# A change to a kernel

A Trainium2 kernel in raw Bass. Each change is traced through the code before it is run; then its result is given, and at the end why.

## The inputs

The reference program's inputs, by name, type and shape:

~~~text
L0_attn_x: float32 [1, 2048, 512]
L0_attn_W_DQ: float32 [128, 512]
L0_attn_W_UQ: float32 [2048, 128]
L0_attn_W_QR: float32 [1024, 128]
L0_attn_W_DKV: float32 [128, 512]
L0_attn_W_UK: float32 [2048, 128]
L0_attn_W_UV: float32 [2048, 128]
L0_attn_W_KR: float32 [64, 512]
L0_attn_W_O: float32 [512, 2048]
L0_ffn_weight: float32 [512, 512]
L0_ffn_lora_A: float32 [8, 16, 512]
L0_ffn_lora_B: float32 [8, 512, 16]
L0_ffn_router_w: float32 [8, 512]
~~~

## The kernel

This version passes the check below. Parts that the changes do not touch are left out, as marked.

~~~python
from contextlib import ExitStack
import concourse.bass as bass
from concourse import mybir
from concourse.alu_op_type import AluOpType as ALU
ACT = mybir.ActivationFunctionType
AX = mybir.AxisListType
F32 = mybir.dt.float32
F32R = mybir.dt.float32r
P = 128
SEQ = 2048
DIM = 512
KC = DIM // P
TILES = SEQ // P
HEADS = 16
LAT = 128
ROT = 64
HALF = ROT // 2
# ... lines 18 to 21 left out
QK_SCALE = (P + ROT) ** -0.5
# ... lines 23 to 25 left out
GROUP = 4
# ... lines 27 to 33 left out
C_KR = C_Q + LAT
C_ALL = C_KR + 2 * ROT
SMALL = C_Q - C_A
COUPLES = TILES // 2
CT = 2 * P
UNITS = 2 * COUPLES
UHEADS = HEADS // 2
# ... lines 41 to 47 stand in the diff
        eng.wait_ge(sem, count)
def raw(ap):
    return ap.bitcast(F32)
class Persistent:
    def __init__(self, nc, ctx):
        def sb(name, shape, dt):
            return ctx.enter_context(nc.sbuf_tensor(name, shape, dt))
        self.cos = sb("cos", [P, SEQ + CT], F32)
        self.sin = sb("sin", [P, SEQ + CT], F32)
# ... lines 57 to 60 left out
        self.cq_h = sb("cq_h", [P, SEQ + CT], F32R)
        self.cq_l = sb("cq_l", [P, SEQ + CT], F32R)
        self.causal = sb("causal", [P, CT], F32)
        self.ones = sb("ones", [P, 32], F32)
class Top:
    def __init__(self, nc, ctx):
        self.head_rows = ctx.enter_context(nc.sbuf_tensor("head_rows", [P, HQ], F32, side="right"))
        self.sums = ctx.enter_context(nc.sbuf_tensor("sums", [P, 512], F32, side="right"))
        with ExitStack() as lent:
            self.q_h, self.q_l, self.rot_hh, self.rot_l0 = (
                lent.enter_context(nc.sbuf_tensor(name, [P, HQ], F32R, side="right"))
                for name in ("q_h0", "q_l0", "rot_hh0", "rot_l0"))
# ... lines 73 to 75 left out
def prepare(nc, keep, x, w_all, w_uq, w_uk, w_qr, lora_b, cos, sin, keys, values, linear, turned_out):
    ctx = ExitStack()
    with ctx:
        def sb(name, shape, dt=F32):
            return ctx.enter_context(nc.sbuf_tensor(name, shape, dt))
        def ps(name, shape):
            return ctx.enter_context(nc.psum_tensor(name, shape, F32))
        def sem(name):
            return ctx.enter_context(nc.semaphore(name))
        x_all = sb("x_all", [P, TILES, DIM])
        w_stage = sb("w_stage", [P, KC, C_ALL])
        w_h = sb("w_h", [P, KC, C_ALL], F32R)
        w_l = sb("w_l", [P, KC, C_ALL], F32R)
        xn = sb("xn", [P, GROUP, DIM])
        y = sb("y", [P, GROUP, DIM])
        qr_stage = sb("qr_stage", [P, 2 * GT])
        b_stage = sb("b_stage", [P, DIM])
        b_h = sb("b_h", [P, DIM], F32R)
# ... lines 94 to 100 stand in the diff
        turn_l = sb("turn_l", [P, GROUP, P], F32R)
        weighted = sb("weighted", [P, GROUP, ER])
        rot_a = sb("rot_a", [P, GT])
        rot_b = sb("rot_b", [P, GT])
        ident = sb("ident", [P, P])
        prod = [[w_stage[:, 2 * n + m // 2, (m % 2) * 512:(m % 2 + 1) * 512] for m in range(4)] for n in range(2)]
        rot_f = [x_all[:, 8 + 2 * n:10 + 2 * n, :] for n in range(2)]
# ... lines 108 to 152 left out
        rope_s = sem("rope_s")
        r_scored = sem("r_scored")
        r_read = sem("r_read")
        r_added = sem("r_added")
        r_high, r_low = sem("r_high"), sem("r_low")
        turned_stored = sem("turned_stored")
        keys_out, values_out, y_out = sem("keys_out"), sem("values_out"), sem("y_out")
        uq = x_all[:, 2 * GROUP:3 * GROUP, :].rearrange("p a n -> p (a n)")
        uk = x_all[:, 3 * GROUP:4 * GROUP, :].rearrange("p a n -> p (a n)")
# ... lines 162 to 168 stand in the diff
            def load_x(g, signal):
                sp.dma_start(x_all[:, g * GROUP:(g + 1) * GROUP, :],
                             x[g * GT:(g + 1) * GT, :].rearrange("(a p) n -> p a n", p=P)).then_inc(signal, 16)
            for a in range(GROUP):
                sp.dma_start(x_all[:, a, :], x[a * P:(a + 1) * P, :]).then_inc(x_first[a], 16)
            for c in range(KC):
# ... lines 175 to 186 left out
            def store_rows(g):
                sp.wait_ge(work_used, WORK * g + GROUP)
                sp.dma_start(values[bass.ds(g * GROUP, GROUP), :, :].rearrange("a p n -> p a n"),
                             raw(value_out[:, :, :])).then_inc(values_out, 16)
                sp.wait_ge(rope_s, ROPE * (g + 1))
                out = keys[bass.ds(g * GROUP, GROUP), :, :]
# ... lines 193 to 200 stand in the diff
                sp.dma_start(linear[bass.ds(g * GROUP, GROUP), :, :].rearrange("a p n -> p a n"),
                             y[:, :, :]).then_inc(y_out, 16)
            store_rows(GROUPS - 1)
            for n in range(2):
                sp.wait_ge(r_low, n + 1)
                sp.dma_start(turned_out[n].rearrange("w p n -> p w n"),
                             raw(rot_hl[n]).rearrange("p w e n -> p w (e n)")).then_inc(turned_stored, 16)
# ... lines 208 to 212 left out
            sp.wait_ge(keys_out, 16 * KEY_STORES * GROUPS)
            sp.wait_ge(values_out, 16 * GROUPS)
            sp.wait_ge(y_out, 16 * (GROUPS - 1 + GROUP))
        @block.gpsimd
        def _(pool):
# ... lines 218 to 222 left out
            for t in (keep.cos, keep.sin, raw(keep.cq_h[:, :]), raw(keep.cq_l[:, :])):
                nc.gpsimd.memset(t[:, SEQ:SEQ + CT], 0.0).then_inc(constants, 1)
# ... lines 225 to 227 left out
            nc.gpsimd.affine_select(out=keep.causal[:, :], in_=keep.causal[:, :], compare_op=ALU.is_ge, fill=0.0,
                                    base=0, pattern=[[1, CT]], channel_multiplier=-1).then_inc(constants, 1)
            nc.gpsimd.memset(keep.ones[:, :], 1.0).then_inc(constants, 1)
        CONSTANTS = 1 + EXPERTS + 4 + 3
        @block.tensor
        def _(pe):
            def absorb():
                pe.wait_ge(uqk_in, 32)
                for h in range(HEADS):
                    mm = pe.matmul(base_ps[:, h // 4, (h % 4) * P:(h % 4 + 1) * P], uq[:, h * P:(h + 1) * P],
                                   uk[:, h * P:(h + 1) * P], start=True, stop=True)
                    if h % 8 == 7:
                        mm.then_inc(absorbed, 1)
            pe.wait_ge(constants, CONSTANTS)
            def turn_x(a, n):
                pe.wait_ge(norm_done, n + a + 1)
                since(pe, turn_used, n + a - 1)
                for c in range(KC):
                    mm = pe.transpose(turn_ps[:, a % 2, c * P:(c + 1) * P], xn[:, a, c * P:(c + 1) * P], ident[:, :])
                mm.then_inc(turned, 1)
            for a in range(GROUP):
                turn_x(a, 0)
            def rotary(n, banks):
                for m in range(4):
                    w, out = slice((4 * n + m) * P, (4 * n + m + 1) * P), banks[:, m // 2, (m % 2) * CT:(m % 2 + 1) * CT]
                    pe.matmul(out, keep.qr_h[:, w], keep.cq_h[:, 0:CT], start=True, stop=False)
                    pe.matmul(out, keep.qr_h[:, w], keep.cq_l[:, 0:CT], start=False, stop=False)
                    mm = pe.matmul(out, keep.qr_l[:, w], keep.cq_h[:, 0:CT], start=False, stop=True)
                mm.then_inc(r_scored, 1)
            def group(g, first=False, last=False):
                for a in range(GROUP):
                    pe.wait_ge(turn_used, GROUP * g + a + 1)
                    since(pe, work_used, WORK * g + (a - 1 if a else 0))
                    n = 0
                    for c in range(KC):
                        if first and a == 0:
                            pe.wait_ge(w_low, c + 1)
                        for xs, ws in ((xt_h, w_h), (xt_l, w_h), (xt_h, w_l)):
                            mm = pe.matmul(work_ps[:, a % 2, 0:SMALL], xs[:, c, a * P:(a + 1) * P],
                                           ws[:, c, C_A:C_Q], start=(n == 0), stop=(n == 3 * KC - 1))
                            n += 1
                    mm.then_inc(worked, 1)
                for k, col in enumerate((C_KV, C_Q, C_KR)):
                    pe.wait_ge(work_used, WORK * g + GROUP + k - 1)
                    n = 0
                    for c in range(KC):
                        for ws, xs in ((w_h, xt_h), (w_l, xt_h), (w_h, xt_l)):
                            mm = pe.matmul(work_ps[:, (GROUP + k) % 2, :], ws[:, c, col:col + P], xs[:, c, :],
                                           start=(n == 0), stop=(n == 3 * KC - 1))
                            n += 1
                    mm.then_inc(worked, 1)
                    if first and k == 0:
                        absorb()
                if first:
                    pe.wait_ge(absorb_split, 2)
                since(pe, y_done, GROUP * g)
                if last:
# ... lines 285 to 287 left out
                for a in range(GROUP):
                    if last and a == 2:
                        pe.wait_ge(r_read, 8)
                    if a == GROUP - 1:
                        pe.wait_ge(weighted_done, g + 1)
                        pe.wait_ge(work_used, WORK * g + GROUP + 2)
                        for b in range(GROUP):
                            mm = pe.transpose(work_ps[:, 1, b * P:(b + 1) * P], weighted[:, b, :], ident[:, :])
                        mm.then_inc(lora_turned, 1)
                    n = 0
                    for c in range(KC):
                        for xs, ws in ((xt_h, w_h), (xt_l, w_h), (xt_h, w_l)):
                            mm = pe.matmul(base_ps[:, a, :], xs[:, c, a * P:(a + 1) * P], ws[:, c, 0:DIM],
                                           start=(n == 0), stop=False)
                            n += 1
                mm.then_inc(based, 1)
                if not last:
# ... lines 305 to 307 left out
                if first:
# ... lines 309 to 314 left out
                if not last:
                    for a in range(2, GROUP):
                        turn_x(a, GROUP * (g + 1))
            group(0, first=True)
            with pe.Fori(1, GROUPS - 1) as g:
                group(g)
            group(GROUPS - 1, last=True)
        @block.scalar
        def _(act):
            def deviations(g):
                act.wait_ge(var_done, g + 1)
                since(act, rstd_done, g)
# ... lines 327 to 343 left out
            def group(g, first=False, last=False):
                since(act, values_out, 16 * g)
# ... lines 346 to 348 left out
                since(act, keys_out, 16 * KEY_STORES * g)
                act.wait_ge(worked, WORK * g + GROUP + 1)
                nc.scalar.copy(key_out[:, :, 0:P],
# ... lines 352 to 354 left out
                if first:
                    for half in range(2):
                        act.wait_ge(absorbed, half + 1)
                        nc.scalar.copy(keep.absorb_h[:, half * HW:(half + 1) * HW],
# ... lines 359 to 361 left out
                if first:
# ... lines 363 to 366 left out
                if not last:
                    deviations(g + 1)
                if last:
# ... lines 370 to 374 left out
                if not last:
# ... lines 376 to 378 left out
                since(act, y_out, 16 * g)
# ... lines 380 to 382 left out
            group(0, first=True)
            with act.Fori(1, GROUPS - 1) as g:
                group(g)
            group(GROUPS - 1, last=True)
        @block.vector
        def _(dve):
            tiles_seen = dve.alloc_register("tiles_seen")
            dve.reg_mov(tiles_seen, GROUP)
            def statistics(g, first=False):
                for a in range(GROUP):
                    if first:
# ... lines 394 to 410 left out
            def turn_x(a, n):
                dve.wait_ge(turn_high, n + a + 1)
                cols = slice(a * P, (a + 1) * P)
# ... lines 414 to 418 left out
            statistics(0, first=True)
# ... lines 420 to 428 left out
            def group(g, first=False, last=False):
                for a in range(GROUP):
                    dve.wait_ge(work_high, (WORK - 1) * g + a + 1)
                    nc.vector.tensor_copy(small[:, a, :], work_ps[:, a % 2, 0:ER + EXPERTS])
                    nc.vector.tensor_tensor(value_out[:, a, P:SV], work_ps[:, a % 2, C_KV - C_A:SMALL],
                                            value_out[:, a, 0:P], ALU.subtract).then_inc(work_used, 1)
                dve.wait_ge(work_high, (WORK - 1) * g + GROUP + 1)
                nc.vector.tensor_tensor(key_out[:, :, P:2 * P], work_ps[:, 0, :].rearrange("p (a t) -> p a t", a=GROUP),
                                        key_out[:, :, 0:P], ALU.subtract).then_inc(work_used, 1)
# ... lines 438 to 441 left out
                expo, best, second, rest = rt[1:]
# ... lines 443 to 454 left out
                then(nc.vector.scalar_tensor_tensor(out=rest[:, :, :], in0=best[:, :, :], scalar=-3.0e38, in1=logits,
                                                    op0=ALU.mult, op1=ALU.add))
                then(nc.vector.tensor_reduce(r1[:, :], rest[:, :, :], AX.X, ALU.max))
                then(nc.vector.tensor_tensor(second[:, :, :], rest[:, :, :], most, ALU.is_equal))
                then(nc.vector.tensor_tensor(rest[:, :, :], second[:, :, :], ranks, ALU.mult))
                then(nc.vector.tensor_reduce(r1[:, :], rest[:, :, :], AX.X, ALU.max))
                then(nc.vector.tensor_tensor(second[:, :, :], rest[:, :, :], most, ALU.is_equal))
                then(nc.vector.tensor_tensor(rest[:, :, :], best[:, :, :], second[:, :, :], ALU.add))
                dve.wait_ge(router_e, g + 1)
                then(nc.vector.tensor_tensor(rest[:, :, :], rest[:, :, :], expo[:, :, :], ALU.mult))
                then(nc.vector.tensor_reduce(r1[:, :], rest[:, :, :], AX.X, ALU.add))
                then(nc.vector.reciprocal(r1[:, :], r1[:, :]))
                nc.vector.scalar_tensor_tensor(out=rw[:, :, :], in0=rest[:, :, :], scalar=LORA_SCALE, in1=most,
# ... lines 468 to 475 left out
                if first:
                    for half in range(2):
                        dve.wait_ge(absorb_high, half + 1)
                        cols = slice(half * HW, (half + 1) * HW)
# ... lines 480 to 484 left out
                if first:
                    dve.wait_ge(rest_in, 48)
                dve.wait_ge(worked, WORK * g + WORK)
                nc.vector.tensor_tensor(rot_a[0:ROT, :], work_ps[0:ROT, 0, :], keep.cos[0:ROT, bass.ds(g * GT, GT)],
                                        ALU.mult).then_inc(rope_s, 1)
                nc.vector.tensor_tensor(rot_b[0:ROT, :], work_ps[ROT:P, 0, :], keep.sin[ROT:P, bass.ds(g * GT, GT)],
                                        ALU.mult).then_inc(work_used, 1)
                dve.wait_ge(work_used, WORK * (g + 1))
                nc.vector.tensor_tensor(rot_a[0:HALF, :], rot_a[0:HALF, :], rot_b[0:HALF, :],
                                        ALU.subtract).then_inc(rope_s, 1)
                nc.vector.tensor_tensor(rot_a[HALF:ROT, :], rot_a[HALF:ROT, :], rot_b[HALF:ROT, :],
# ... lines 496 to 504 stand in the diff
                    nc.vector.tensor_tensor(b_l[:, :], b_stage[:, :], b_h[:, :], ALU.subtract).then_inc(rest_low, 1)
                    dve.wait_ge(rest_high, 2)
                    nc.vector.tensor_tensor(keep.qr_l[:, :], qr_stage[:, :], keep.qr_h[:, :], ALU.subtract).then_inc(rest_low, 1)
                    dve.wait_ge(x_next, 16)
                if not last:
                    if not first:
# ... lines 511 to 515 left out
                if last:
# ... lines 517 to 524 left out
                if last:
                    low_queries(1)
                if not last:
                    for a in range(GROUP):
                        turn_x(a, GROUP * (g + 1))
            def turn_queries(n, banks):
                dve.wait_ge(r_scored, n + 1)
                cos, sin = (w[:, 0:CT].unsqueeze(1).to_broadcast([P, 2, CT]) for w in (keep.cos, keep.sin))
                even, odd = (banks[:, eo, :].rearrange("p (g t) -> p g t", g=2) for eo in range(2))
                for out, rows, angle in zip(prod[n], (even, odd, even, odd), (cos, sin, sin, cos)):
                    nc.vector.tensor_tensor(out.rearrange("p (g t) -> p g t", g=2), rows, angle, ALU.mult).then_inc(r_read, 1)
# ... lines 536 to 543 left out
            group(0, first=True)
            with dve.Fori(1, GROUPS - 1) as g:
                group(g)
            group(GROUPS - 1, last=True)
FULL, CORNER, LATE = range(3)
class Unit:
    def __init__(self, couple, par, added):
        self.couple, self.par = couple, par
        self.added = added
        self.n = 2 * couple + par
        last = isinstance(couple, int) and couple == COUPLES - 1
        self.has_next = not (last and par == 1)
        self.has_second = not last
        self.next_couple = couple + par
def sweep(eng, pair):
    def two(t, unit, k, prev):
        pair(t, unit, k, 0, FULL, prev)
        pair(t + 1, unit, k + 1, 1, FULL, FULL)
    def units(m, before, added, prev):
        for par in range(2):
            unit = Unit(m, par, added + par * (4 * m + 2))
            t = before + par * (2 * m + 2)
            pair(t, unit, 2 * m, 0, CORNER, prev)
            pair(t + 1, unit, 2 * m + 1, 1, LATE, CORNER)
            prev = LATE
            if not (isinstance(m, int) and m == 0):
                two(t + 2, unit, 0, LATE)
                prev = FULL
                if not (isinstance(m, int) and m == 1):
                    with eng.Fori(1, m) as n:
                        two(t + 2 + 2 * n, unit, 2 * n, FULL)
    units(0, 0, 0, None)
    units(1, 4, 4, LATE)
    done, adds = eng.alloc_register("pairs_done"), eng.alloc_register("adds_done")
    eng.reg_mov(done, 12)
    eng.reg_mov(adds, 16)
    with eng.Fori(2, COUPLES - 1) as m:
        units(m, eng.snap(done, min_val=12, max_val=PAIRS), eng.snap(adds, min_val=16, max_val=2 * PAIRS), FULL)
        eng.reg_add(done, done, 4 * m + 4)
        eng.reg_add(adds, adds, 8 * m + 4)
    before = PAIRS - 4 * COUPLES
# ... lines 585 to 591 stand in the diff
        def sb(name, shape, dt=F32):
            return ctx.enter_context(nc.sbuf_tensor(name, shape, dt))
        def sem(name):
            return ctx.enter_context(nc.semaphore(name))
        key_slot = [sb(f"key_slot{n}", [P, SK], F32R) for n in range(2)]
        value_slot = [sb(f"value_slot{n}", [P, SV], F32R) for n in range(2)]
        q_h = [top.q_h, sb("q_h1", [P, HQ], F32R)]
        q_l = [top.q_l, sb("q_l1", [P, HQ], F32R)]
        rot_hh = [top.rot_hh, sb("rot_hh1", [P, HQ], F32R)]
        rot_l0 = [top.rot_l0, sb("rot_l01", [P, HQ], F32R)]
        prob = [sb(f"prob{n}", [P, HW]) for n in range(2)]
        prob_h = [sb(f"prob_h{n}", [P, HW], F32R) for n in range(2)]
        prob_l = [sb(f"prob_l{n}", [P, HW], F32R) for n in range(2)]
# ... lines 605 to 609 left out
        early_sums = sb("early_sums", [EARLY * UHEADS, CT])
        score_ps = ctx.enter_context(nc.psum_tensor("score_ps", [P, 2, HW], F32))
        out_ps = ctx.enter_context(nc.psum_tensor("out_ps", [P, 4, 512], F32))
        zeroed = sem("zeroed")
        keys_in, values_in = sem("keys_in"), sem("values_in")
        scored = sem("scored")
        exp_done = sem("exp_done")
        bounded = sem("bounded")
        clipped = sem("clipped")
        high_done = sem("high_done")
        begun = sem("begun")
        summed = sem("summed")
# ... lines 622 to 627 stand in the diff
        r_scored = sem("r_scored")
        r_read = sem("r_read")
        r_step = sem("r_step")
        passed = sem("passed")
        scattered = sem("scattered")
        first_scattered = sem("first_scattered")
        summed_up = sem("summed_up")
        sums_read = sem("sums_read")
        weights_in = sem("weights_in")
        early_in, inverted, inverses_out = sem("early_in"), sem("inverted"), sem("inverses_out")
        heads_stored, sums_stored = sem("heads_stored"), sem("sums_stored")
# ... lines 639 to 649 stand in the diff
            def pair(t, unit, k, slot, kind, prev):
                loaded = 16 * t
                if not isinstance(t, int):
                    sp.reg_mov(loads_before, loaded)
                    loaded = sp.snap(loads_before, min_val=0, max_val=16 * PAIRS)
                since(sp, scored, 2 * (t - 1))
                since(sp, keys_in, loaded)
                sp.dma_start(raw(key_slot[slot][:, :]), one_of(keys, k)).then_inc(keys_in, 16)
                since(sp, weighed, 2 * (t - 1))
                since(sp, values_in, loaded)
                sp.dma_start(raw(value_slot[slot][:, :]), one_of(values, k)).then_inc(values_in, 16)
            sweep(sp, pair)
            sp.wait_ge(heads_stored, 16 * (UNITS - 1))
            sp.wait_ge(sums_stored, 16 * (UNITS - 1))
            sp.wait_ge(weights_in, 32)
            sp.wait_ge(inverses_out, 16)
# ... lines 666 to 672 stand in the diff
                pool.wait_ge(sums_read, n + 1)
                pool.dma_start(one_of(sums_out, n).rearrange("(q g) t -> q (g t)", g=2),
                               sums[0:P:32, :]).then_inc(sums_stored, 16)
            queries = pool.alloc_register("queries")
            pool.reg_mov(queries, 3)
            def during(n, par, first=False, has_next=True, has_second=True):
                if has_next:
                    since(pool, passed, 16 * n)
# ... lines 681 to 683 left out
                if not first:
                    store(n - 1)
                if has_second:
                    pool.wait_ge(r_step, 4 * n + 4)
                    pool.dma_start(turned[bass.ds(n + 2, 1), :, :, :].rearrange("a w p n -> p (a w) n"),
                                   raw(rot_hl[:, :, :, :]).rearrange("p w e n -> p w (e n)")).then_inc(passed, 16)
            during(0, 0, first=True)
# ... lines 691 to 694 left out
            during(UNITS - 2, 0, has_second=False)
            pool.wait_ge(sums_stored, 16 * EARLY)
            pool.dma_start(early_sums[:, :], sums_out[0:EARLY].rearrange("u h t -> (u h) t")).then_inc(early_in, 16)
            pool.wait_ge(scored, 2 * (PAIRS - 2 * COUPLES) + 1)
            pool.dma_start(top.wo[:, :, :], w_o).then_inc(weights_in, 16)
            during(UNITS - 1, 1, has_next=False, has_second=False)
# ... lines 701 to 704 left out
        @block.tensor
        def _(pe):
            def latent(couple, heads, half):
                tokens = bass.ds(couple * CT, CT)
                for h in range(HH):
                    head = heads * UHEADS + half * HH + h
                    w, out = slice(head * P, (head + 1) * P), score_ps[:, half, h * CT:(h + 1) * CT]
                    pe.matmul(out, keep.absorb_h[:, w], keep.cq_h[:, tokens], start=True, stop=False)
                    pe.matmul(out, keep.absorb_h[:, w], keep.cq_l[:, tokens], start=False, stop=False)
                    mm = pe.matmul(out, keep.absorb_l[:, w], keep.cq_h[:, tokens], start=False, stop=True)
                mm.then_inc(q_scored, 1)
            def rotary(couple, heads):
                tokens = bass.ds(couple * CT, CT)
                for n in range(4):
                    w = slice((4 * heads + n) * P, (4 * heads + n + 1) * P)
                    out = out_ps[:, 2 + n // 2, (n % 2) * CT:(n % 2 + 1) * CT]
                    pe.matmul(out, keep.qr_h[:, w], keep.cq_h[:, tokens], start=True, stop=False)
                    pe.matmul(out, keep.qr_h[:, w], keep.cq_l[:, tokens], start=False, stop=False)
                    mm = pe.matmul(out, keep.qr_l[:, w], keep.cq_h[:, tokens], start=False, stop=True)
                mm.then_inc(r_scored, 1)
            def sum_up(par, bank):
                for q in range(4):
                    mm = pe.matmul(bank[q * 32:(q + 1) * 32, :], keep.ones[:, :],
# ... lines 728 to 734 stand in the diff
                        return heads[:, half * HH:(half + 1) * HH, P:CT]
                    return buffer[:, half * HW + c * 512:half * HW + (c + 1) * 512]
                for c in range(1 if kind == LATE else 2):
                    out = score_ps[:, half, c * 512:(c + 1) * 512]
# ... lines 739 to 747 stand in the diff
                first = kind == CORNER
                for c in range(2):
                    if turned_before is not None:
                        pe.wait_ge(r_read, 4 * turned_before + 2 * c + 2)
                    out = out_ps[:, 2 * half + c, :]
                    cols = slice(c * 512, (c + 1) * 512)
                    p_h, p_l = prob_h[half][:, cols], prob_l[half][:, cols]
                    if kind == LATE:
                        out = out.rearrange("p (h t) -> p h t", t=CT)[:, :, P:CT]
# ... lines 757 to 768 stand in the diff
                    since(pe, scattered, 16 * SPREADS * n)
                if kind == LATE and unit.has_next:
                    pe.wait_ge(q_split, 2 * n + 3)
                since(pe, exp_done, 2 * t - 1)
                scores(0, par, slot, kind)
                if prev in (LATE, FULL):
                    pe.wait_ge(values_in, 16 * t)
                    weigh(t - 1, 0, 1 - slot, prev, kind == CORNER)
                if kind == LATE and unit.has_next:
                    pe.wait_ge(q_split, 2 * n + 4)
                since(pe, exp_done, 2 * t)
                scores(1, par, slot, kind)
                if prev is not None:
                    if prev == CORNER:
                        since(pe, out_read, 2 * n)
                    weigh(t - 1, 1, 1 - slot, prev, kind == CORNER, n if prev == CORNER and unit.has_second else None)
                if kind == CORNER:
                    if prev is not None:
                        pe.wait_ge(summed, unit.added)
                        pe.wait_ge(out_read, 2 * n - 1)
                        sum_up(1 - par, out_ps[:, 0, :])
                    if unit.has_next:
                        for half in range(2):
                            pe.wait_ge(exp_done, 2 * t + 1 + half)
                            latent(unit.next_couple, 1 - par, half)
                    pe.wait_ge(values_in, 16 * (t + 1))
                    since(pe, sums_read, n)
                    weigh(t, 0, slot, CORNER, False)
                    if unit.has_second:
                        since(pe, out_read, 2 * n)
# ... lines 799 to 805 stand in the diff
                weigh(PAIRS - 1, half, 1, FULL, True)
            pe.wait_ge(exp_done, 2 * PAIRS)
            pe.wait_ge(summed, 2 * (PAIRS - UNITS))
            sum_up(1, score_ps[:, 0, 0:512])
        @block.scalar
        def _(act):
            def latent_high(unit, par, half):
                act.wait_ge(q_scored, 2 * unit + half + 1)
                nc.scalar.copy(q_h[par][:, half * HW:(half + 1) * HW], score_ps[:, half, :]).then_inc(q_high, 1)
            def read_out(unit, half):
                if half == 0:
                    since(act, heads_stored, 16 * unit)
                nc.scalar.copy(head_rows[:, half * HW:(half + 1) * HW],
                               out_ps[:, 2 * half:2 * half + 2, :]).then_inc(out_read, 1)
            def read_sums(n, bank):
                act.wait_ge(summed_up, n + 1)
                since(act, sums_stored, 16 * n)
                nc.scalar.copy(sums[:, :], bank[:, 0:512]).then_inc(sums_read, 1)
            def pair(t, unit, k, slot, kind, prev):
                n, par = unit.n, unit.par
                width = HW // 2 if kind == LATE else HW
                def exponential(half):
                    act.wait_ge(scored, 2 * t + half + 1)
                    since(act, split, 2 * t + half - 1)
                    if kind == LATE:
                        act.wait_ge(begun, 2 * n + half + 1)
                    if kind == FULL:
                        act.wait_ge(summed, unit.added + 2 * k + half + 1)
                    if kind == CORNER and prev is not None:
                        act.wait_ge(summed, unit.added + half - 1)
                    nc.scalar.activation(prob[half][:, 0:width], score_ps[:, half, 0:width], ACT.Exp,
                                         scale=QK_SCALE).then_inc(exp_done, 1)
                def high(half):
                    act.wait_ge(clipped, 2 * t + half + 1)
                    since(act, weighed, 2 * t + half - 1)
                    nc.scalar.copy(prob_h[half][:, 0:width], prob[half][:, 0:width]).then_inc(high_done, 1)
                def begin(half):
                    since(act, summed_up, n - 1)
                    act.wait_ge(clipped, 2 * t + half + 1)
                    nc.scalar.copy(total[par][:, half * HW:(half + 1) * HW], prob[half][:, :]).then_inc(begun, 1)
                if kind != CORNER:
                    for half in range(2):
                        exponential(half)
                        high(half)
                    return
                exponential(0)
                if prev is not None:
                    act.wait_ge(weighed, 2 * t - 1)
                    read_out(n - 1, 0)
                high(0)
                exponential(1)
                begin(0)
                high(1)
                if prev is not None:
                    read_sums(n - 1, out_ps[:, 0, :])
                    act.wait_ge(weighed, 2 * t)
# ... lines 862 to 870 left out
            for half in range(2):
                act.wait_ge(weighed, 2 * PAIRS - 1 + half)
                read_out(UNITS - 1, half)
            read_sums(UNITS - 1, score_ps[:, 0, :])
        @block.vector
        def _(dve):
            def latent_low(unit, par, half):
                dve.wait_ge(q_high, 2 * unit + half + 1)
                cols = slice(half * HW, (half + 1) * HW)
                nc.vector.tensor_tensor(q_l[par][:, cols], score_ps[:, half, :], q_h[par][:, cols],
                                        ALU.subtract).then_inc(q_split, 1)
            def turn(n, couple):
                dve.wait_ge(r_scored, n + 1)
                tokens = bass.ds(couple * CT, CT)
                cos, sin = (w[:, tokens].unsqueeze(1).to_broadcast([P, 2, CT]) for w in (keep.cos, keep.sin))
                even, odd = (out_ps[:, 2 + eo, :].rearrange("p (g t) -> p g t", g=2) for eo in range(2))
                for out, rows, angle in zip(prod, (even, even, odd, odd), (cos, sin, sin, cos)):
                    nc.vector.tensor_tensor(out[:, :].rearrange("p (g t) -> p g t", g=2), rows, angle,
# ... lines 889 to 893 left out
            def split_turned(n):
                since(dve, passed, 16 * n)
# ... lines 896 to 900 left out
            def by_head(half, kind):
                tokens = P if kind == LATE else CT
                return prob[half][:, 0:HH * tokens].rearrange("p (h t) -> p h t", t=tokens)
            def clip(t, n, half, kind):
                p = prob[half][:, 0:HH * (P if kind == LATE else CT)]
                dve.wait_ge(exp_done, 2 * t + half + 1)
                if kind == FULL:
# ... lines 908 to 910 left out
                dve.wait_ge(bounded, 4 * n + (2 if kind == LATE else 0) + half + 1)
# ... lines 912 to 914 left out
            def add(t, par, half, kind):
                sums = total[par][:, half * HW:(half + 1) * HW].rearrange("p (h t) -> p h t", t=CT)
                sums = sums[:, :, P if kind == LATE else 0:CT]
                dve.wait_ge(clipped, 2 * t + half + 1)
                nc.vector.tensor_tensor(sums, sums, by_head(half, kind), ALU.add).then_inc(summed, 1)
            def low(t, half, kind):
                p, p_h, p_l = (b[half][:, 0:HH * (P if kind == LATE else CT)] for b in (prob, prob_h, prob_l))
                dve.wait_ge(high_done, 2 * t + half + 1)
                nc.vector.tensor_tensor(p_l, p, p_h, ALU.subtract).then_inc(split, 1)
            def pair(t, unit, k, slot, kind, prev):
                n, par = unit.n, unit.par
                clip(t, n, 0, kind)
                if prev == LATE:
                    dve.wait_ge(begun, 2 * n if kind == CORNER else 2 * n + 2)
                if prev == FULL:
                    dve.wait_ge(summed, unit.added - 2 if kind == CORNER else unit.added + 2 * k)
                if prev in (LATE, FULL):
                    add(t - 1, 1 - par if kind == CORNER else par, 1, prev)
                low(t, 0, kind)
                clip(t, n, 1, kind)
                if kind == LATE:
                    dve.wait_ge(begun, 2 * n + 1)
                if kind == FULL:
                    dve.wait_ge(summed, unit.added + 2 * k + 1)
                if kind != CORNER:
                    add(t, par, 0, kind)
                low(t, 1, kind)
                if kind == CORNER:
# ... lines 943 to 945 left out
                    if unit.has_second:
                        turn(n, unit.couple + 1)
                if unit.has_second:
                    if kind == LATE and isinstance(unit.couple, int) and unit.couple == 0:
                        add_turned(n)
                        split_turned(n)
                    if kind == FULL and prev == LATE:
                        add_turned(n)
                    if kind == FULL and isinstance(k, int) and k == 1:
                        split_turned(n)
                if not unit.has_next and kind == FULL and isinstance(k, int) and k == 1:
# ... lines 957 to 962 left out
            add(PAIRS - 1, 1, 1, FULL)
def combine(nc, top, x, heads_in, sums_in, inverses, linear, out):
    ctx = ExitStack()
    with ctx:
        def sb(name, shape, dt=F32):
            return ctx.enter_context(nc.sbuf_tensor(name, shape, dt))
        def sem(name):
            return ctx.enter_context(nc.semaphore(name))
        SCALED, SPLIT = (4, 7), (10, 13)
        late_sums = sb("late_sums", [(UNITS - EARLY) * UHEADS, CT])
        merged_h = sb("merged_h", [P, HEADS, DIM], F32R)
        merged_l = sb("merged_l", [P, HEADS, DIM], F32R)
        rows = [sb(f"rows{n}", [P, HEADS, P]) for n in range(2)]
# ... lines 976 to 983 left out
        sum_ps = ctx.enter_context(nc.psum_tensor("sum_ps", [P, 2, DIM], F32))
# ... lines 985 to 1004 left out
        block = ctx.enter_context(nc.Block())
# ... lines 1006 to 1009 left out
        @block.sync
        def _(sp):
            def load_rows(t, par):
                since(sp, rows_split, 2 * (t - 1))
                tokens = slice(par * P, (par + 1) * P)
                for half in range(2):
                    unit, heads = bass.ds(t - par + half, 1), slice(half * UHEADS, (half + 1) * UHEADS)
                    sp.dma_start(rows[par][:, heads, :], heads_in[unit, :, :].rearrange(
                        "a p (h t) -> (a p) h t", t=CT)[:, :, tokens]).then_inc(rows_in[par], 16)
# ... lines 1019 to 1021 left out
            def load_rest(t, par):
                since(sp, finished, t - 1)
# ... lines 1024 to 1049 left out
        @block.gpsimd
# ... lines 1051 to 1059 left out
        @block.tensor
        def _(pe):
            for h in range(HEADS):
                since(pe, merge_split, h - 3)
                pe.matmul(merge_ps[:, h % 4, :], top.uv[:, h, :], top.wo[:, h, :], start=True, stop=True).then_inc(merged, 1)
            def couple(n, first=False):
                for par in range(2):
                    t = 2 * n + par
                    since(pe, times[par], n)
                    for half in range(2):
                        pe.wait_ge(rows_split, 2 * t + half + 1)
                        for h in range(half * UHEADS, (half + 1) * UHEADS):
                            if first and par == 0:
# ... lines 1073 to 1075 left out
                            mm = pe.matmul(sum_ps[:, par, :], rows_l[par][:, h, :], merged_h[:, h, :],
                                           start=False, stop=(h == HEADS - 1))
                    mm.then_inc(projected[par], 1)
            couple(0, first=True)
            with pe.Fori(1, COUPLES) as n:
                couple(n)
        @block.scalar
        def _(act):
            def high_half(t, par, half):
                heads = slice(half * UHEADS, (half + 1) * UHEADS)
                act.wait_ge(scaled, 2 * t + half + 1)
                nc.scalar.copy(rows_h[par][:, heads, :], rows[par][:, heads, :]).then_inc(rows_high, 1)
            def high_rows(t, par, n):
                since(act, projected[par], n)
                for half in range(2):
                    high_half(t, par, half)
            def gates(par, n):
                act.wait_ge(gate_in[par], 32 * (n + 1))
                since(act, times[par], n)
# ... lines 1095 to 1107 left out
        @block.vector
        def _(dve):
            def scale_half(par, n, half):
                heads = slice(half * UHEADS, (half + 1) * UHEADS)
                dve.wait_ge(rows_in[par], 32 * (n + 1))
                dve.wait_ge(scale_spread[par], n + 1)
                nc.vector.tensor_tensor(rows[par][:, heads, :], rows[par][:, heads, :], scale[par][:, heads, :],
                                        ALU.mult).then_inc(scaled, 1)
            def split_half(t, par, half):
                heads = slice(half * UHEADS, (half + 1) * UHEADS)
                dve.wait_ge(rows_high, 2 * t + half + 1)
                nc.vector.tensor_tensor(rows_l[par][:, heads, :], rows[par][:, heads, :], rows_h[par][:, heads, :],
# ... lines 1120 to 1128 left out
            def finish(t, par, n):
                dve.wait_ge(projected[par], n + 1)
                dve.wait_ge(gated, t + 1)
                since(dve, stored[par], 16 * n)
# ... lines 1133 to 1160 left out
def program(nc, x, w_all, w_uq, w_uk, w_qr, lora_b, w_uv, w_o, cos, sin, out):
    keys = nc.dram_tensor("keys", [TILES, P, SK], F32, kind="Internal").ap()
    values = nc.dram_tensor("values", [TILES, P, SV], F32, kind="Internal").ap()
    linear = nc.dram_tensor("linear", [TILES, P, DIM], F32, kind="Internal").ap()
    heads_rows = nc.dram_tensor("heads_rows", [UNITS, P, HQ], F32, kind="Internal").ap()
    sums = nc.dram_tensor("sums_rows", [UNITS, UHEADS, CT], F32, kind="Internal").ap()
    inverses = nc.dram_tensor("inverses", [UNITS, UHEADS, CT], F32, kind="Internal").ap()
# ... lines 1168 to 1175 left out
def layout(L0_attn_x, L0_attn_W_DQ, L0_attn_W_UQ, L0_attn_W_QR, L0_attn_W_DKV, L0_attn_W_UK, L0_attn_W_UV,
# ... lines 1177 to 1184 left out
    w_qr = L0_attn_W_QR.reshape(2, 4, 2, HALF, 2, LAT).transpose(5, 0, 4, 2, 1, 3).reshape(LAT, 2 * GT)
    inv_freq = np.float32(10000.0) ** (-np.arange(0, ROT, 2, dtype=np.float32) / np.float32(ROT))
    angle = np.tile(inv_freq[:, None] * np.arange(SEQ, dtype=np.float32)[None, :], (P // HALF, 1))
# ... lines 1188 to 1194 left out
def kernel(**inputs):
# ... lines 1196 to 1200 left out
    args = [nc.dram_tensor(n, a.shape, mybir.dt.from_np(a.dtype), kind="ExternalInput").ap() for n, a in arrays.items()]
    args.append(nc.dram_tensor("out", (SEQ, DIM), F32, kind="ExternalOutput").ap())
# ... lines 1203 to 1205 left out
~~~

## The check

Each version is built for the chip and then run in the instruction-level simulator with its race detector on. The run must end, and the outputs must be finite and agree with the reference within bounds. A version can fail by a data race, a semaphore race, a deadlock, NaN or inf, wrong values, a read of memory that it has not written, or a refusal by the build. The simulator fills memory that was never written with NaN and refuses most reads of bytes that still belong to an earlier tile. The race detector takes semaphore waits and drains, with what follows from them, as order. Queue order serves between TensorE's matmuls and transposes, except in the row-tile case below; on another engine it does not order a compute instruction's write after an earlier compute instruction's read, whatever the distance. It also counts as data races, when nothing orders them, two engines on one PSUM bank and 32-partition quadrant, reads included; two matmuls from different row tiles of one tiling mode into one bank and quadrant; and two Pool instructions in which different Q7 cores both read or both write the same 16 partitions, the cores being counted from each operand's start partition. A wait on an engine's compute instruction covers its earlier compute instructions. Most reads of SBUF or PSUM bytes last written under another tensor's name are refused, padding included.

## Change 1, to the kernel above

~~~diff
--- before.py
+++ after.py
@@ -41,7 +41,7 @@
 HQ = UHEADS * CT
 HW = HQ // 2
 HH = UHEADS // 2
-SK = 3 * P
+SK = 4 * P
 SV = 2 * P
 def since(eng, sem, count):
     if not isinstance(count, int) or count > 0:
@@ -94,7 +94,7 @@
         b_l = sb("b_l", [P, DIM], F32R)
         xt_h = sb("xt_h", [P, KC, GT], F32R)
         xt_l = sb("xt_l", [P, KC, GT], F32R)
-        key_out = sb("key_out", [P, GROUP, SK], F32R)
+        key_out = sb("key_out", [P, GROUP, 3 * P], F32R)
         value_out = sb("value_out", [P, GROUP, SV], F32R)
         small = sb("small", [P, GROUP, ER + EXPERTS])
         turn_h = sb("turn_h", [P, GROUP, P], F32R)
@@ -162,7 +162,7 @@
         WORK = GROUP + 3
         ROUTER = 15
         ROPE = 5
-        KEY_STORES = 5
+        KEY_STORES = 9
         block = ctx.enter_context(nc.Block())
         @block.sync
         def _(sp):
@@ -193,8 +193,10 @@
                 sp.dma_start(out[:, :, 0:2 * P].rearrange("a p n -> p a n"),
                              raw(key_out[:, :, 0:2 * P])).then_inc(keys_out, 16)
                 for n in range(4):
-                    rows = out[:, (n // 2) * ROT:(n // 2 + 1) * ROT, 2 * P:SK].rearrange("a (f e) n -> e f a n", e=2)
-                    sp.dma_start(rows[n % 2], raw(key_out[n * HALF:(n + 1) * HALF, :, 2 * P:SK])).then_inc(keys_out, 16)
+                    for block in (2, 3):
+                        to = (n // 2) ^ (block - 2)
+                        rows = out[:, to * ROT:(to + 1) * ROT, block * P:(block + 1) * P].rearrange("a (f e) n -> e f a n", e=2)
+                        sp.dma_start(rows[n % 2], raw(key_out[n * HALF:(n + 1) * HALF, :, 2 * P:3 * P])).then_inc(keys_out, 16)
             with sp.Fori(0, GROUPS - 1) as g:
                 store_rows(g)
                 sp.wait_ge(y_done, GROUP * (g + 1))
@@ -496,9 +498,9 @@
                                         ALU.add).then_inc(rope_s, 1)
                 dve.wait_ge(rope_s, ROPE * g + 3)
                 turned_keys = rot_a[0:ROT, :].rearrange("p (a t) -> p a t", a=GROUP)
-                nc.vector.tensor_copy(key_out[0:ROT, :, 2 * P:SK], turned_keys).then_inc(rope_s, 1)
+                nc.vector.tensor_copy(key_out[0:ROT, :, 2 * P:3 * P], turned_keys).then_inc(rope_s, 1)
                 dve.wait_ge(rope_s, ROPE * g + 4)
-                nc.vector.tensor_tensor(key_out[ROT:P, :, 2 * P:SK], turned_keys, key_out[0:ROT, :, 2 * P:SK],
+                nc.vector.tensor_tensor(key_out[ROT:P, :, 2 * P:3 * P], turned_keys, key_out[0:ROT, :, 2 * P:3 * P],
                                         ALU.subtract).then_inc(rope_s, 1)
                 if first:
                     dve.wait_ge(rest_high, 1)
@@ -585,7 +587,7 @@
     units(COUPLES - 1, before, 2 * before - 2 * (UNITS - 2), FULL)
 PAIRS = 2 * COUPLES * (COUPLES + 1)
 EARLY = UNITS - 2
-SPREADS = 3
+SPREADS = 4
 def attend(nc, keep, top, keys, values, turned, w_uv, w_o, heads_out, sums_out, inverses):
     ctx = ExitStack()
     with ctx:
@@ -622,6 +624,7 @@
         split = sem("split")
         weighed = sem("weighed")
         out_read = sem("out_read")
+        score_straight, weigh_straight = sem("score_straight"), sem("weigh_straight")
         q_scored = sem("q_scored")
         q_high = sem("q_high")
         q_split = sem("q_split")
@@ -639,11 +642,16 @@
         block = ctx.enter_context(nc.Block())
         def one_of(ap, n):
             return ap[bass.ds(n, 1), :, :].rearrange("a p n -> (a p) n")
+        def chunks(ap):
+            return ap.rearrange("r (h c n) -> r h c n", h=2, c=2)
         def gather(eng, n, par, signal):
             mine = turned[bass.ds(n, 1), :, :, :]
-            for to, rows, part in ((rot_hh, 0, 0), (rot_hh, ROT, 0), (rot_l0, 0, 1)):
-                eng.dma_start(raw(to[par][rows:rows + ROT, :]).rearrange("r (q n) -> r q n", q=4),
-                               mine[:, part, :, :].rearrange("a (q f) (e n) -> (f e) (a q) n", q=4, e=2)).then_inc(signal, 16)
+            for rows in (0, ROT):
+                eng.dma_start(raw(rot_hh[par][rows:rows + ROT, :]).rearrange("r (q n) -> r q n", q=4),
+                               mine[:, 0, :, :].rearrange("a (q f) (e n) -> (f e) (a q) n", q=4, e=2)).then_inc(signal, 16)
+            for c in range(2):
+                eng.dma_start(chunks(raw(rot_l0[par][c * ROT:(c + 1) * ROT, :]))[:, :, c, :],
+                               mine[:, 1, :, :].rearrange("a (h c f) (e n) -> c (f e) (a h) n", h=2, c=2, e=2)[c]).then_inc(signal, 16)
         @block.sync
         def _(sp):
             loads_before = sp.alloc_register("loads_before")
@@ -666,7 +674,9 @@
         @block.gpsimd
         def _(pool):
             for n in range(2):
-                nc.gpsimd.memset(raw(rot_l0[n][ROT:P, :]), 0.0).then_inc(zeroed, 1)
+                for c in range(2):
+                    rest = slice((1 - c) * ROT, (2 - c) * ROT)
+                    nc.gpsimd.memset(chunks(raw(rot_l0[n][rest, :]))[:, :, c, :], 0.0).then_inc(zeroed, 1)
             def store(n):
                 pool.wait_ge(out_read, 2 * n + 2)
                 pool.dma_start(one_of(heads_out, n), head_rows[:, :]).then_inc(heads_stored, 16)
@@ -728,7 +738,7 @@
                                    total[par][:, q * 512:(q + 1) * 512], start=True, stop=True)
                 mm.then_inc(summed_up, 1)
             def scores(half, par, slot, kind):
-                key_high, key_low, key_rot = (key_slot[slot][:, n * P:(n + 1) * P] for n in range(3))
+                key_high, key_low, *key_rot = (key_slot[slot][:, n * P:(n + 1) * P] for n in range(4))
                 def columns(buffer, c):
                     if kind == LATE:
                         heads = buffer[:, :].rearrange("p (h t) -> p h t", t=CT)
@@ -739,10 +749,53 @@
                     pe.matmul(out, key_high, columns(q_h[par], c), start=True, stop=False)
                     pe.matmul(out, key_high, columns(q_l[par], c), start=False, stop=False)
                     pe.matmul(out, key_low, columns(q_h[par], c), start=False, stop=False)
-                    pe.matmul(out, key_rot, columns(rot_hh[par], c), start=False, stop=False)
-                    mm = pe.matmul(out, key_rot, columns(rot_l0[par], c), start=False, stop=True)
+                    mm = pe.matmul(out, key_rot[0], columns(rot_hh[par], c), start=False, stop=False)
+                    if kind == LATE:
+                        mm.then_inc(score_straight, 1)
+                    if kind == LATE:
+                        lows = columns(rot_l0[par], c)
+                        for n in range(2):
+                            mm = pe.matmul(out[:, n * CT:(n + 1) * CT].rearrange("p (h t) -> p h t", t=P), key_rot[n],
+                                           lows[:, 2 * n:2 * n + 2, :], start=False, stop=n == 1)
+                    else:
+                        mm = pe.matmul(out, key_rot[c], columns(rot_l0[par], c), start=False, stop=True)
                 mm.then_inc(scored, 1)
-            def weigh(t, half, slot, kind, last, turned_before=None):
+            ROWS = (slice(0, ROT), slice(ROT, P))
+            def half_scores(full, half, par, slot, crossed):
+                if crossed:
+                    pe.wait_ge(score_straight, full + half + 1)
+                key_high, key_low, *key_rot = (key_slot[slot][:, n * P:(n + 1) * P] for n in range(4))
+                blocks = [(key_high, key_high, q_h), (key_high, key_high, q_l), (key_low, key_low, q_h)]
+                if crossed:
+                    blocks.append((key_rot[1], key_rot[0], rot_hh))
+                else:
+                    blocks += [(key_rot[0], key_rot[1], rot_hh), (key_rot[0], key_rot[1], rot_l0)]
+                for n, (upper, lower, moving) in enumerate(blocks):
+                    for r, keys_of in enumerate((upper, lower)):
+                        c = 1 - r if crossed else r
+                        mm = pe.matmul(score_ps[:, half, c * 512:(c + 1) * 512], keys_of[ROWS[r], :],
+                                       moving[par][ROWS[r], half * HW + c * 512:half * HW + (c + 1) * 512],
+                                       start=n == 0 and not crossed, stop=n == len(blocks) - 1 and crossed)
+                mm.then_inc(scored if crossed else score_straight, 1)
+            def half_weigh(full, t, half, slot, kind, crossed):
+                if crossed:
+                    pe.wait_ge(weigh_straight, full + half + 1)
+                else:
+                    pe.wait_ge(values_in, 16 * (t + 1))
+                    pe.wait_ge(split, 2 * t + half + 1)
+                    pe.wait_ge(weighed, 2 * t + half - 1)
+                high, low = value_slot[slot][:, 0:P], value_slot[slot][:, P:SV]
+                for n, (values_of, weights) in enumerate(((high, prob_h), (high, prob_l), (low, prob_h))):
+                    for r in range(2):
+                        c = 1 - r if crossed else r
+                        out = out_ps[:, 2 * half + c, :]
+                        moving = weights[half][ROWS[r], c * 512:(c + 1) * 512]
+                        if kind == LATE:
+                            out = out.rearrange("p (h t) -> p h t", t=CT)[:, :, P:CT]
+                            moving = weights[half][ROWS[r], c * CT:(c + 1) * CT].rearrange("p (h t) -> p h t", t=P)
+                        mm = pe.matmul(out, values_of[ROWS[r], :], moving, start=False, stop=False)
+                mm.then_inc(weighed if crossed else weigh_straight, 1)
+            def weigh(t, half, slot, kind, last, turned_before=None, late=False):
                 pe.wait_ge(split, 2 * t + half + 1)
                 high, low = value_slot[slot][:, 0:P], value_slot[slot][:, P:SV]
                 first = kind == CORNER
@@ -757,12 +810,22 @@
                         cols = slice(c * 256, (c + 1) * 256)
                         p_h, p_l = (p[half][:, cols].rearrange("p (h t) -> p h t", t=P) for p in (prob_h, prob_l))
                     pe.matmul(out, high, p_h, start=first, stop=False)
-                    pe.matmul(out, high, p_l, start=False, stop=False)
+                    mm = pe.matmul(out, high, p_l, start=False, stop=False)
+                    if c == 0 and late:
+                        mm.then_inc(weigh_straight, 1)
                     mm = pe.matmul(out, low, p_h, start=False, stop=last)
                 mm.then_inc(weighed, 1)
             def pair(t, unit, k, slot, kind, prev):
                 n, par = unit.n, unit.par
                 pe.wait_ge(keys_in, 16 * (t + 1))
+                if kind == FULL:
+                    full = unit.added + 2 * k + 2
+                    for half in range(2):
+                        since(pe, exp_done, 2 * t - 1 + half)
+                        for crossed in (False, True):
+                            half_scores(full, half, par, slot, crossed)
+                            half_weigh(full, t - 1, half, 1 - slot, prev, crossed)
+                    return
                 if kind == CORNER:
                     pe.wait_ge(q_split, 2 * n + 2)
                     pe.wait_ge(first_scattered, 16 * SPREADS)
@@ -773,7 +836,7 @@
                 scores(0, par, slot, kind)
                 if prev in (LATE, FULL):
                     pe.wait_ge(values_in, 16 * t)
-                    weigh(t - 1, 0, 1 - slot, prev, kind == CORNER)
+                    weigh(t - 1, 0, 1 - slot, prev, kind == CORNER, late=kind == LATE)
                 if kind == LATE and unit.has_next:
                     pe.wait_ge(q_split, 2 * n + 4)
                 since(pe, exp_done, 2 * t)
@@ -781,7 +844,8 @@
                 if prev is not None:
                     if prev == CORNER:
                         since(pe, out_read, 2 * n)
-                    weigh(t - 1, 1, 1 - slot, prev, kind == CORNER, n if prev == CORNER and unit.has_second else None)
+                    weigh(t - 1, 1, 1 - slot, prev, kind == CORNER, n if prev == CORNER and unit.has_second else None,
+                          late=kind == LATE)
                 if kind == CORNER:
                     if prev is not None:
                         pe.wait_ge(summed, unit.added)
@@ -799,7 +863,7 @@
                         rotary(unit.couple + 1, par)
             latent(0, 0, 0)
             latent(0, 0, 1)
-            pe.wait_ge(zeroed, 2)
+            pe.wait_ge(zeroed, 4)
             sweep(pe, pair)
             pe.wait_ge(values_in, 16 * PAIRS)
             for half in range(2):
~~~

### Trace

**Step 1. The hunks.**
- `SK = 4 * P`: each key row in `keys` and each `key_slot` grows from 384 to 512 columns.
- `key_out` stays 3*P wide.
- `KEY_STORES` goes 5 -> 9.
- `store_rows` stores the rotary block twice, into blocks 2 and 3, with the row halves swapped in block 3.
- Two vector writes are respelled with `3 * P`.
- `SPREADS` goes 3 -> 4.
- Semaphores `score_straight` and `weigh_straight` are new.
- `gather` splits its `rot_l0` part into two DMAs by chunk c.
- Four memsets replace two on `rot_l0`.
- `scores` takes two rotary key blocks; LATE splits its last matmul and increments `score_straight`.
- `half_scores` and `half_weigh` are new: 64-row matmuls over the `score_ps` and `out_ps` banks.
- `weigh` gets `late` and may increment `weigh_straight`.
- `pair` takes a FULL path that returns early.
- The `zeroed` wait goes 2 -> 4.

**Step 2. Key stores.** Is the count of 9 right? One store for columns 0:256, plus 4*2 = 8, gives 9. For n=0, block 2 goes to row half 0 and block 3 to half 1; for n=2 the halves are 1 and 0. With n%2 picking the parity, all 128 rows of both blocks are written once. The loop name `block` is local to `store_rows`, so the `block.gpsimd` decorators still see the Block. The source columns `2 * P:3 * P` exist in `key_out`. Nothing fails here.

**Step 3. rot_l0.** A unit has 4 chunks of 512 columns, q = 2h + c. The gather for c writes rows 64c..64c+63, chunks (h, c), from source rows (h c f), f = 32. The destination is [64, 2, 512] and the source after `[c]` is [64, 2, 512]. The memset for c covers the other 64 rows of the same chunks. The regions are disjoint and together cover every byte. Four memsets meet `zeroed >= 4`. The gather issues 2 + 2 = 4 DMAs, which is `SPREADS`. This closes, apart from the gather call sites, which are left out.

**Step 4. Scores values.** Chunk 0 has its lows in rows 0-63, and `key_rot[0]` holds the high keys there. Chunk 1 has its lows in rows 64-127, and `key_rot[1]` (block 3) holds the swapped rows, so high keys meet the lows again. LATE takes heads 0,1 with `key_rot[0]` and heads 2,3 with `key_rot[1]`, and each output is 256 columns of the bank. The shapes agree: [P, 2, 128] on both sides. For `half_scores` crossed, r=0 goes to bank 1 with `key_rot[1]` rows 0-63 (low keys) and `rot_hh`; r=1 goes to bank 0 with `key_rot[0]` rows 64-127. The arithmetic is the same full product.

**Step 5. Row tiles in score_ps.** Matmuls from two row tiles of one tiling mode in one bank and quadrant must be separated by a wait or an explicit drain, since `PSUM_COLLISION` can be raised otherwise, as the Trainium skill's PSUM page states for matmuls of different row tiles of one tiling mode. Straight writes r=0 to c=0 and r=1 to c=1. The crossed set starts after `score_straight >= full + half + 1`. Count: LATE gives one per half, so 2 per LATE pair (its c loop has one trip), and FULL gives 2 per pair. `unit.added` is 2 per non-CORNER pair of earlier units. At unit 2 (couple 1, par 0, added 4), t=6, k=0, full = 6. Before it, LATE pairs t=1, 3, 5 give 6. The straight set of half 0 gives 7, and the wait asks for 7. It is met exactly. The next straight write to these banks waits on `exp_done >= 2t - 1 + half`, which is the exponential of (t-1, half), itself after `scored`. That closes the score side.

**Step 6. Row tiles in out_ps.** The crossed set waits `weigh_straight, full + half + 1`, the same target of 7 at t=6. Who increments `weigh_straight`? `half_weigh` straight gives one per call. `weigh` gives one, under `if c == 0 and late`. `late=kind == LATE` appears at two calls.
- The first sits under `if prev in (LATE, FULL)`. A LATE pair always comes from `pair(t + 1, unit, 2 * m + 1, 1, LATE, CORNER)`, so prev is CORNER and the branch is skipped. When this branch runs on the non-FULL path, kind is CORNER and `late` is False.
- The second, under `if prev is not None`, runs in a LATE pair for half 1 of the CORNER before it: one increment.
- Half 0 of the CORNER is weighed by `weigh(t, 0, slot, CORNER, False)`, where `late` keeps its default False.

So a LATE pair accounts for 1, not 2.

**Step 7. Run by hand.**
- t=0 CORNER: 0.
- t=1 LATE: 1.
- t=2 CORNER, prev LATE: weighs both halves of t=1 and half 0 of t=2, none late; stays 1.
- t=3 LATE: 2.
- t=4 CORNER: 2.
- t=5 LATE: 3.
- t=6 FULL, added 4, k=0, full 6: straight half 0 of `half_weigh(6, 5, 0, ...)` makes 4. The crossed call then waits for 7.

The only later increments come from the tensor queue itself, behind this wait. No other engine increments the semaphore. The value stays at 4 and the queue stops.

**Step 8. Is some hidden increment possible?** The lines of `scores`, `weigh`, `pair` and the tail of the tensor block are all printed between the listing and the diff (739-747, 757-768, 799-805). The name is also new, so an unprinted unchanged line cannot increment it. The semaphore is created once in `attend`, without a starting value. The finding stands on every schedule.

**Step 9. Consequence on other engines.** Scalar waits for `weighed` in `high(0)` of t=7 and for `scored` at t=7. Vector waits for `exp_done`; sync waits for `weighed`. None of these can release the tensor queue.

**Step 10. Could something fail earlier?** `half_weigh` straight waits on `values_in`, `split` and `weighed >= 2*5 - 1 = 9`, which is weigh (4, half 0), the previous writer of those banks. Operands start at partitions 0 and 64, both allowed. 64-row moving operands go up to 512 columns, one bank. `stop=n == 1` in LATE leaves the first 256 columns without their own stop, but the flag has no effect on the chip. `key_slot` grows 512 bytes each, 1 KiB in total; the full sum cannot be formed from printed lines. Before t=6 all attend matmuls use all 128 rows, so no row-tile conflict arises earlier.

**Step 11. Weighing.** The rearranged DMAs and the swapped key block hold. The certain fault is the count of `weigh_straight`, 4 against 7, at the first FULL pair, with the tensor queue as the only producer. A refusal for space is only a remote alternative. The forecast is a deadlock.

Verdict before the run: it deadlocks (chance of passing: 3 in 100).

### Result

The version deadlocked.

~~~text
DeadlockException: Deadlock detected!
simulate(): machine quiescent with 40 timeline(s) still parked — deadlock:
  core 0 I-1535: parked on SemWait { wait: SyncWait { sync_type: semaphore, id: 165, ant_name: Some("weighed"), wait_mode: sem_ge_imm, wait_value: Some(12), wait_reg: None }, receive_overhead_ns: 0 }
  core 0 I-2571: parked on SemWait { wait: SyncWait { sync_type: semaphore, id: 168, ant_name: Some("weigh_straight"), wait_mode: sem_ge_imm, wait_value: Some(7), wait_reg: None }, receive_overhead_ns: 29 }
~~~

## Trying a fix

Steps 6 and 7 found this fault: the parked wait for `weigh_straight` 7 is the crossed half 0 call at t=6, with the count at 4. The wait for `weighed` 12 fits the value load of t=7. Each CORNER's half 0 weighing must supply the missing increment.

~~~diff
--- before.py
+++ after.py
@@ -858,5 +858,5 @@
                     pe.wait_ge(values_in, 16 * (t + 1))
                     since(pe, sums_read, n)
-                    weigh(t, 0, slot, CORNER, False)
+                    weigh(t, 0, slot, CORNER, False, late=True)
                     if unit.has_second:
                         since(pe, out_read, 2 * n)
~~~

Each unit now gives two increments outside `half_weigh`, half 0 in the CORNER pair and half 1 in the LATE pair. Three units give 6 before t=6, and the straight call makes 7. Each FULL pair adds two, so the count keeps pace with `unit.added + 2 * k + 2`. The patch allocates nothing. The risk is a fault in the FULL path past t=6 that the hang hid; the row-tile order and key blocks look sound on recount. Chance of passing: 85 in 100.

The patched version passed the check.

The run confirms that the count is now met up to the last FULL pair and that outputs agree; the patched version was not run on a chip. It cures the fault, with the waits between row tiles kept, and gives up nothing. The cause says the half 0 weighing "must supply the missing increment". It need not: incrementing for both `c` in the LATE pair's half 1 weighing would also give two per unit. No run tested any single hunk alone.

## Why change 1 failed

The deciding rule comes from the code: a wait's count must be reachable from increments that do not depend on that wait; here the missing ones were queued behind it. Before the change these lines needed no such wait, since score and weigh matmuls used all 128 rows and queue order served between them.

A chip would hang too, as the Trainium skill's page on hangs lists unsatisfiable semaphore waits as a usual cause; not run.

The trace in hindsight. The forecast of a deadlock was right, by the true cause. Steps 6 and 7 decided it.

Step 9 is false in three places. "`high(0)` of t=7": scalar already stops in `high(0)` of t=6, which needs `weighed` at 11 while it stands at 10. "`scored` at t=7": scalar never gets there. "Vector waits for `exp_done`": at t=6 `exp_done` reaches 13, and `low` waits for `high_done` at 13. None of this alters the outcome.

Step 3 left the gather call sites open, and step 10 the space sum. The build reached simulation, and the patched version keeps the new gather and the wider slots, which settles both for this check.

To carry over. When a new semaphore's wait borrows another counter's formula, tabulate its increments per unit, each half and each pair kind, up to each wait, and compare the totals. Check especially a call that leaves a default flag False.
